# Routing loop of the expert layer: Vector-engine row sums, norm scales, top-two choice and slot assignment split into small steps and interleaved across groups

A Trainium2 kernel in raw Bass, reviewed for correctness before it was run.

## The reference

~~~python
import numpy as np
import jax
import jax.numpy as jnp
def _softmax(x, axis=-1):
    return jax.nn.softmax(x, axis=axis)
def _gelu(x):
    return jax.nn.gelu(x, approximate=True)
def _silu(x):
    return jax.nn.silu(x)
def _sigmoid(x):
    return jax.nn.sigmoid(x)
def _layernorm(x, axis=-1, eps=1e-05):
    m = jnp.mean(x, axis=axis, keepdims=True)
    v = jnp.var(x, axis=axis, keepdims=True)
    return (x - m) / jnp.sqrt(v + eps)
def _scatter_add(tgt, idx, src, axis=0):
    return tgt.at[idx].add(src)
def _segment_sum(src, seg, n):
    return jax.ops.segment_sum(src, seg, n)
kernel_name = 'mk_gps_d1_gnn_r8_8505ab'
def setup_inputs(seed: int=0):
    np.random.seed(seed)
    _w = jnp.asarray
    def _rec_inputs():
        import jax
        import jax.numpy as jnp
        _gk = jax.random.key(seed)
        x = -0.0003929 + 0.9999 * jax.random.normal(jax.random.fold_in(_gk, 1), (6250, 256), jnp.float32)
        src = jax.random.randint(jax.random.fold_in(_gk, 2), (100000,), 0, 6250, jnp.int32)
        dst = jax.random.randint(jax.random.fold_in(_gk, 3), (100000,), 0, 6250, jnp.int32)
        _o = jnp.argsort(dst, stable=True)
        src = src[_o]
        dst = dst[_o]
        edge_weight = 0.00540447 + 1.00226 * jax.random.normal(jax.random.fold_in(_gk, 12), (100000,), jnp.float32)
        return (x, src, dst, edge_weight)
    x, src, dst, edge_weight = _rec_inputs()
    def _L0_gnn_setup():
        import jax, jax.numpy as jnp
        import numpy as np
        from itertools import combinations
        NDIM = 256
        BATCH = 8192
        def _build_mat(rots, idx_i, idx_j, ndim):
            def step(mat, t):
                i, j, theta = t
                c = jnp.cos(theta)
                s = jnp.sin(theta)
                ri = mat[i]
                rj = mat[j]
                mat = mat.at[i].set(c * ri - s * rj)
                mat = mat.at[j].set(s * ri + c * rj)
                return (mat, None)
            mat0 = jnp.eye(ndim, dtype=rots.dtype)
            mat, _ = jax.lax.scan(step, mat0, (idx_i, idx_j, rots))
            return mat.T
        key = jax.random.key(seed)
        k1, k2 = jax.random.split(key)
        pairs = np.array(list(combinations(range(NDIM), 2)), dtype=np.int32)
        return {'x': jax.random.normal(k1, (BATCH, NDIM), dtype=jnp.float32), 'rots': jax.random.normal(k2, (pairs.shape[0],), dtype=jnp.float32), 'idx_i': jnp.asarray(pairs[:, 0]), 'idx_j': jnp.asarray(pairs[:, 1])}
    _L0_gnn_all = _L0_gnn_setup()
    _L0_gnn_in = {k: v for k, v in _L0_gnn_all.items() if k in ()}
    del _L0_gnn_all
    def _L0_mix_setup():
        import jax, jax.numpy as jnp
        import numpy as np
        BN_EPS = 1e-05
        key = jax.random.key(seed)
        ks = jax.random.split(key, 4)
        B, N, D = (8, 1024, 256)
        outD = 256
        s = 1.0 / np.sqrt(D)
        return {'feature': jax.random.normal(ks[0], (B, N, D), dtype=jnp.float32), 'W_qk': jax.random.normal(ks[1], (2, D, D), dtype=jnp.float32) * s, 'b_qk': jnp.zeros((2, D), dtype=jnp.float32), 'W_v': jax.random.normal(ks[2], (D, outD), dtype=jnp.float32) * s, 'b_v': jnp.zeros((outD,), dtype=jnp.float32), 'gamma': jnp.ones((D,), dtype=jnp.float32), 'beta': jnp.zeros((D,), dtype=jnp.float32)}
    _L0_mix_all = _L0_mix_setup()
    _L0_mix_in = {k: v for k, v in _L0_mix_all.items() if k in ('W_qk', 'b_qk', 'W_v', 'b_v', 'gamma', 'beta')}
    del _L0_mix_all
    def _L0_ffn_setup():
        import jax, jax.numpy as jnp
        import numpy as np
        E = 8
        K = 2
        D = 256
        H = 512
        DOUT = 256
        EPS = 1e-05
        key = jax.random.key(seed)
        ks = jax.random.split(key, 9)
        s = 0.02
        return {'x': jax.random.normal(ks[0], (4, 1024, D), jnp.float32), 'gamma': 1.0 + 0.05 * jax.random.normal(ks[1], (D,), jnp.float32), 'beta': 0.05 * jax.random.normal(ks[2], (D,), jnp.float32), 'Wr': 0.01 * jax.random.normal(ks[3], (D, E), jnp.float32), 'br': jnp.zeros((E,), jnp.float32), 'W1': s * jax.random.normal(ks[4], (E, D, H), jnp.float32), 'b1': s * jax.random.normal(ks[5], (E, H), jnp.float32), 'W2': s * jax.random.normal(ks[6], (E, H, DOUT), jnp.float32), 'b2': s * jax.random.normal(ks[7], (E, DOUT), jnp.float32)}
    _L0_ffn_all = _L0_ffn_setup()
    _L0_ffn_in = {k: v for k, v in _L0_ffn_all.items() if k in ('gamma', 'beta', 'Wr', 'br', 'W1', 'b1', 'W2', 'b2')}
    del _L0_ffn_all
    return {'x': x, 'src': src, 'dst': dst, 'edge_weight': edge_weight, 'L0_mix_W_qk': _L0_mix_in['W_qk'], 'L0_mix_b_qk': _L0_mix_in['b_qk'], 'L0_mix_W_v': _L0_mix_in['W_v'], 'L0_mix_b_v': _L0_mix_in['b_v'], 'L0_mix_gamma': _L0_mix_in['gamma'], 'L0_mix_beta': _L0_mix_in['beta'], 'L0_ffn_gamma': _L0_ffn_in['gamma'], 'L0_ffn_beta': _L0_ffn_in['beta'], 'L0_ffn_Wr': _L0_ffn_in['Wr'], 'L0_ffn_br': _L0_ffn_in['br'], 'L0_ffn_W1': _L0_ffn_in['W1'], 'L0_ffn_b1': _L0_ffn_in['b1'], 'L0_ffn_W2': _L0_ffn_in['W2'], 'L0_ffn_b2': _L0_ffn_in['b2']}
def reference(x, src, dst, edge_weight, L0_mix_W_qk, L0_mix_b_qk, L0_mix_W_v, L0_mix_b_v, L0_mix_gamma, L0_mix_beta, L0_ffn_gamma, L0_ffn_beta, L0_ffn_Wr, L0_ffn_br, L0_ffn_W1, L0_ffn_b1, L0_ffn_W2, L0_ffn_b2):
    import jax
    import jax.numpy as jnp
    def _L0_gnn_ref(x, rots, idx_i, idx_j):
        import jax, jax.numpy as jnp
        import numpy as np
        from itertools import combinations
        NDIM = 256
        BATCH = 8192
        def _build_mat(rots, idx_i, idx_j, ndim):
            def step(mat, t):
                i, j, theta = t
                c = jnp.cos(theta)
                s = jnp.sin(theta)
                ri = mat[i]
                rj = mat[j]
                mat = mat.at[i].set(c * ri - s * rj)
                mat = mat.at[j].set(s * ri + c * rj)
                return (mat, None)
            mat0 = jnp.eye(ndim, dtype=rots.dtype)
            mat, _ = jax.lax.scan(step, mat0, (idx_i, idx_j, rots))
            return mat.T
        m = _build_mat(rots, idx_i, idx_j, x.shape[-1])
        return x @ m
    def _L0_mix_ref(feature, W_qk, b_qk, W_v, b_v, gamma, beta):
        import jax, jax.numpy as jnp
        import numpy as np
        BN_EPS = 1e-05
        QK = jnp.einsum('bnd,kde->bkne', feature, W_qk) + b_qk[None, :, None, :]
        value = jnp.einsum('bnd,de->bne', feature, W_v) + b_v
        query = QK[:, 0]
        key = QK[:, 1]
        sm = jax.nn.softmax(key, axis=1)
        lam = jnp.einsum('bnd,bne->bde', sm, value)
        mean = jnp.mean(lam, axis=(0, 2), keepdims=True)
        var = jnp.var(lam, axis=(0, 2), keepdims=True)
        bn = (lam - mean) * jax.lax.rsqrt(var + BN_EPS)
        bn = bn * gamma[None, :, None] + beta[None, :, None]
        return jnp.einsum('bnd,bde->bne', query, bn)
    def _L0_ffn_ref(x, gamma, beta, Wr, br, W1, b1, W2, b2):
        import jax, jax.numpy as jnp
        import numpy as np
        E = 8
        K = 2
        D = 256
        H = 512
        DOUT = 256
        EPS = 1e-05
        mu = jnp.mean(x, axis=-1, keepdims=True)
        var = jnp.mean(jnp.square(x - mu), axis=-1, keepdims=True)
        xn = (x - mu) * jax.lax.rsqrt(var + EPS) * gamma + beta
        logits = jnp.einsum('bsd,de->bse', xn, Wr) + br
        top_vals, top_idx = jax.lax.top_k(logits, K)
        w = jax.nn.softmax(top_vals, axis=-1)
        w_full = jnp.einsum('bsk,bske->bse', w, jax.nn.one_hot(top_idx, E, dtype=w.dtype))
        y = jnp.zeros(x.shape[:-1] + (DOUT,), x.dtype)
        for e in range(E):
            h = jax.nn.gelu(jnp.einsum('bsd,dh->bsh', xn, W1[e]) + b1[e], approximate=False)
            y_e = jnp.einsum('bsh,hd->bsd', h, W2[e]) + b2[e]
            y = y + y_e * w_full[..., e, None]
        return y
    xn = _layernorm(x, axis=-1)
    x = x + _L0_gnn_ref(xn, edge_weight, src, dst) + _L0_mix_ref(xn[None], L0_mix_W_qk, L0_mix_b_qk, L0_mix_W_v, L0_mix_b_v, L0_mix_gamma, L0_mix_beta)[0]
    x = x + _L0_ffn_ref(_layernorm(x, axis=-1)[None], L0_ffn_gamma, L0_ffn_beta, L0_ffn_Wr, L0_ffn_br, L0_ffn_W1, L0_ffn_b1, L0_ffn_W2, L0_ffn_b2)[0]
    return x
_drawn_inputs = setup_inputs
def setup_inputs(seed=0):
    import zlib
    import numpy as np
    out = dict(_drawn_inputs(seed))
    spreads = {'L0_mix_b_qk': (0.0, 0.1),
     'L0_mix_b_v': (0.0, 0.1),
     'L0_mix_gamma': (1.0, 0.2),
     'L0_mix_beta': (0.0, 0.277),
     'L0_ffn_br': (0.0, 0.8)}
    factors = {'edge_weight': 48.496,
     'L0_ffn_gamma': 8.0,
     'L0_ffn_beta': 8.0,
     'L0_ffn_Wr': 8.0,
     'L0_ffn_W1': 8.0,
     'L0_ffn_b1': 59.333,
     'L0_ffn_W2': 8.0,
     'L0_ffn_b2': 64.0}
    for name, (base, spread) in spreads.items():
        noise = np.random.default_rng([zlib.crc32(name.encode()), seed]).standard_normal(out[name].shape)
        drawn = base * np.exp(spread * noise) if base else spread * noise
        out[name] = jnp.asarray(drawn.astype(out[name].dtype))
    for name, factor in factors.items():
        out[name] = (out[name] * factor).astype(out[name].dtype)
    return out
~~~

## The kernel before

This version passed the check below.

Parts that the change does not touch are left out, as marked.

~~~python
from contextlib import ExitStack
import concourse.bass as bass
from concourse import mybir
F32 = mybir.dt.float32
BF16 = mybir.dt.bfloat16
I32 = mybir.dt.int32
U32 = mybir.dt.uint32
ALU = mybir.AluOpType
ACT = mybir.ActivationFunctionType
AX_X = mybir.AxisListType.X
P = 128
PI = 3.141592653589793
MAGIC = 12582912.0
TURN_HI = 6.28125
TURN_MID = 0.0019350051879882812
TURN_LO = 2.0 * PI - TURN_HI - TURN_MID
def gnn_layer(nc, x, src, dst, edge_weight, W_qk, b_qk, W_v, b_v, bn_gamma, bn_beta,
              gamma, beta, Wr, br, W1, b1, W2, b2, out):
    N, D = x.shape
    NE = src.shape[0]
    NX, _, H = W1.shape
    KB = D // P
    NT = (N + P - 1) // P
    FULL = N // P
    TAIL = N - FULL * P
    EPS = 1e-5
    EP = 125
    EL = NE // EP
    EVEN = EP - EP % 16
    BL = 200
    NB = NE // BL
    REC = 4
    HREC = 5
    CAP = P - 2
    G = 3
    HALVES = tuple(tuple(range(h, min(h + 2, G))) for h in range(0, G, 2))
    RAW = G * CAP // 2
    RAWS = (NE + RAW - 1) // RAW
    BK = 16
    PB = EL // BK
    HB = 7
    HL = 80
    HP = HB * EL // HL
    HC = 9
    RC = 33
    NCH = HC + RC
    RB = 11
    PH = HL // BK
    CK = 3
    NGR, HG = NCH // CK, HC // CK
    HK, RK = 16, 10
    HS = HG * HK
    STEPS = HS + (NGR - HG) * RK
    WIDE = 3 * 2
    LEVELS = 6
    NEWT = 2 * LEVELS
    FB = 4
    GRP = 4 * P
    STRIDE = N + P + 22
    PASS = (N + P - 1) // P + NX
    MT = 2 * (PASS + PASS % 2)
    HALF = NX * STRIDE + P
    NR = NX + 1
    TOKEN, MEAN, DEV, GATE = D, D + 1, D + 2, D + 3
    DM = D + 6
    DC = D + 2 * NX + 2
    AVG = D + 2 * NX
    NXF = 4
    QS = FULL // 4 + 1
    LEAST = ((N + P - 1) // P + 1) // 2
    EARLY = 17
    assert NCH % CK == 0 and HC % CK == 0 and HP * HL == HB * EL and HL % BK == 0 and RC == 3 * RB and EP * EL == NE and EL % BL == 0 and TAIL and D == 2 * P and H % P == 0 and MT <= P and 4 <= EARLY < LEAST and 3 * (EARLY - 1) >= NT - 1
    ctx = ExitStack()
    with ctx:
        def sb(name, shape, dt=F32):
            return ctx.enter_context(nc.sbuf_tensor(name, shape, dt))
        def sem(name):
            return ctx.enter_context(nc.semaphore(name))
        def dram(name, shape, dt=F32):
            return nc.dram_tensor(name, shape, dt).ap()
# ... lines 81 to 167 left out
        GT = chunk(G, KB * P)
# ... lines 169 to 207 left out
        RING, RING_P = 6, 4
# ... lines 209 to 218 left out
        AB = table(2, KB, STEPS)
# ... lines 220 to 344 left out
        twin_banks = [ctx.enter_context(nc.psum_tensor(f"banks{i}", [P, 1024], F32)) for i in range(4)]
# ... lines 346 to 352 left out
        S = {}
# ... lines 354 to 367 left out
        def chain(eng, s):
            n = [0]
            def link(ins):
                n[0] += 1
                ins.then_inc(s, 1)
                eng.wait_ge(s, n[0])
            link.n = n
# ... lines 375 to 388 left out
        RANGED, SUMMED, HEAD_SUMMED, TOTALLED, SPLIT, LOW_A, LOW_B, HIGH, HIST_READ, BLOCKS, PAIRED, PAIRS_READ, HEADED, FACTORS, PICKED, PLACED, GAM_IN, SCANNED, CARRIED, RESCALED, SCALED = range(1, 22)
        HEAD_IN, ENDS, HEADS, ANGLES, DIFFERED, CLAMPED, NUMBERS_OUT, PAIR_RECORDS = range(1, 9)
        HIST, BASES, PAIR_SUMS, TURNED, ROW, BACK, TURNED_BACK, OVERS, U_A, U_B, SWAPPED = range(1, 12)
        ROWS_OF, FULL_ROWS, HISTORY, SCALES, FLUSHED = range(1, 6)
        PERF = 6
        LATE_COL = 3584
# ... lines 395 to 405 left out
        SPANS = ((0, HG, 0), (HG, 2 * HG, HS), (2 * HG, NGR, HS + HG * RK))
# ... lines 407 to 428 left out
        def by_block(v, c0, c1, n, parts=EP):
            return v[0:parts, c0:c1].rearrange("p (c a) -> p c a", a=1).broadcast_to([parts, c1 - c0, n])
        def over_tiles(v, nt):
            return v.rearrange("p (a d) -> p a d", a=1).broadcast_to([v.shape[0], nt, v.shape[1]])
        def half_of(q, h):
            return 2 * q - 1 + h if q else 0
        def group(q):
            return (4, P) if q else (1, TAIL)
        def first_tile(q):
            return 4 * (q - 1) if q else FULL
        BATCH = ((FULL, NT), (0, 4), (4, 8), (8, 16), (16, 32), (32, FULL))
# ... lines 440 to 554 left out
        def _(pool):
# ... lines 556 to 567 left out
            nc.gpsimd.memset(reglen[:, :, 0:NX], float(STRIDE)).then_inc(S["const"], 1)
            nc.gpsimd.memset(reglen[:, :, NX:NR], float(P) / 2).then_inc(S["const"], 1)
            nc.gpsimd.memset(ntile[:, :, NX:NR], 0.5).then_inc(S["const"], 1)
            link(nc.gpsimd.memset(walk[:, 0, :], 0.0))
            link(nc.gpsimd.memset(walk[:, 0, 0:NX - 1], 1.0))
# ... lines 573 to 683 left out
            def gather_pairs():
                pool.wait_ge(S["pos_seen"], 1)
                settle(pool)
                TTp(found[:, :], seen[:, 1, :], found[:, :], ALU.add).then_inc(S["found_own"], 1)
                pool.wait_ge(S["found_own"], 1)
                settle(pool)
                TSp(idx[:, 1, :], found[:, :], 0.5, None, ALU.mult).then_inc(S["idx_set"], 1)
                gather_recs(0)
            def gather_steps(k):
                pool.wait_ge(S["flds_own"], k * PERF)
                settle(pool)
                TSp(idx[:, 1, :], rawpos[:, :], float(NE), None, ALU.min).then_inc(S["idx_set"], 1)
                gather_recs(k)
            def gather_rest(b):
# ... lines 698 to 788 left out
            def send_row(t, c):
                r = P if t < FULL else TAIL
                nc.gpsimd.indirect_dma_start(
                    out=send_d, out_offset=bass.IndirectOffsetOnAxis(ap=slot_all[0:r, t, c:c + 1], axis=0),
                    in_=row_all[0:r, t, :], in_offset=None).then_inc(S["next_sent" if c else "top_sent"], 16)
            for q in range(NG12 + 1):
                pool.wait_ge(S["z_ready"], q + 1)
                pool.wait_ge(S["slot_ready"], q + 1)
                for t in range(first_tile(q), min(first_tile(q) + 4, NT)):
                    send_row(t, 0)
# ... lines 799 to 845 left out
        def _(act):
# ... lines 847 to 852 left out
            def norm_rows(q, b):
                W = width(q)
# ... lines 855 to 881 left out
            def turned_exps(q):
                W = width(q)
# ... lines 884 to 890 left out
            def exps(q):
                W = width(q)
# ... lines 893 to 946 left out
            act.wait_ge(S["sines"], 4)
            nc.scalar.activation(h_cos, h_cos, ACT.Sin, bias=small[0:HP, 13:14], scale=-1.0).then_inc(S["sines"], 1)
            nc.scalar.activation(sine, erec[:, :, 3], ACT.Sin).then_inc(S["sines"], 1)
            nc.scalar.activation(cosine, cosine, ACT.Sin, bias=small[0:EP, 13:14], scale=-1.0).then_inc(S["sines"], 2)
            table_of(ACT.Exp)
            end_step(4)
# ... lines 953 to 975 left out
            act.wait_ge(S["sines"], 10)
            nc.scalar.activation(cos_of[:, HC:NCH], cos_of[:, HC:NCH], ACT.Sin, bias=small[:, 13:14], scale=-1.0).then_inc(S["sines"], 1)
            search_in()
            def onehot_rows(c, m):
# ... lines 980 to 985 left out
                act.wait_ge(S["abs_own"], m)
                nc.scalar.activation(onehot[:, c % RING, :], onehot[:, c % RING, :], ACT.Relu, bias=1.0, scale=-1.0).then_inc(S["onehot_ok"], 1)
            for c in range(NCH):
                if not by_vector(c):
# ... lines 990 to 1010 left out
            def inverse_so_far(k):
                act.wait_ge(S["Y_done"], k * NEWT + (2 * LEVELS))
                nc.scalar.activation(Jt[:, :, :], Yt[:, :, :], ACT.Copy).then_inc(S["Jt_own"], 1)
            def scaled(k, which, gs):
                act.wait_ge(S["Ot_ready" if which else "Rt_ready"], k + 1)
                if which == 0:
# ... lines 1017 to 1058 left out
            def norms(q, nt=4, r=P):
                act.wait_ge(S["std_need"], q + 1)
                at = first_tile(q)
                dev = row_all[0:r, at:at + nt, DEV]
# ... lines 1063 to 1066 left out
                act.wait_ge(S["squared"], q + 1)
                nc.scalar.activation(dev, dev, ACT.Sqrt, bias=eps_sq[0:r, :], scale=(1.0 + EPS) / D).then_inc(S["std_done"], 1)
            def normed(q, nt=4, r=P):
                act.wait_ge(S["scl_ready"], q + 1)
# ... lines 1071 to 1073 left out
                last.then_inc(S["z_ready"], 1)
            norms(0, *group(0))
            for q in range(NG12 + 1):
                if q < NG12:
                    norms(q + 1, *group(q + 1))
                normed(q, *group(q))
            act.wait_ge(S["ends_ready"], 1)
            for e in range(NX // 2, NX):
# ... lines 1082 to 1085 left out
            def moe_in(i, b):
                act.wait_ge(S["xmT_psum"], i + 1)
                for kb in range(KB):
                    last = nc.scalar.activation(xmT[b][:, kb * P:(kb + 1) * P], bank[b][:, kb * P:(kb + 1) * P], ACT.Identity,
                                                bias=bet_c[:, kb:kb + 1], scale=gam_c[:, kb:kb + 1])
                last.then_inc(S["xmT_done"], 1)
            def moe_gelu(i, b):
# ... lines 1093 to 1121 left out
        def _(dve):
            link = chain(dve, S["dve"])
            TT, TS, STT = nc.vector.tensor_tensor, nc.vector.tensor_scalar, nc.vector.scalar_tensor_tensor
            link(nc.vector.memset(mv[:, :, :], 0.0))
            link(nc.vector.memset(Mrot[:, :, :], 0.0))
            own = chain(dve, S["dve_own"])
            def row_stats(loaded, lo, hi):
                dve.wait_ge(S[loaded], 16)
                for t in range(lo, hi):
                    last = nc.vector.bn_stats(stats[:, t, :], x_all[:, t, :])
                own(last)
                for t in range(lo, hi):
                    last = nc.vector.bn_aggr(mv[:, t, :], stats[:, t, :])
                return last
            def tail_stats():
                dve.wait_ge(S["xld_tail"], 32)
                own(nc.vector.bn_stats(stats[0:TAIL, FULL, :], x_all[0:TAIL, FULL, :]))
                return nc.vector.bn_aggr(mv[0:TAIL, FULL, :], stats[0:TAIL, FULL, :])
            def scales(i):
                dve.wait_ge(S["act"], i + 1)
                t0, t1 = BATCH[i]
                own(nc.vector.reciprocal(rstd[:, t0:t1], stdv[:, t0:t1]))
                STT(nmr[:, t0:t1], mv[:, t0:t1, 0], -1.0, rstd[:, t0:t1], ALU.mult, ALU.mult).then_inc(S["rstd_ready"], 1)
            tail_stats().then_inc(S["xstats_ok"], 1)
# ... lines 1146 to 1153 left out
            PERM = 2
            def maxima(q):
                W = width(q)
                now, was = top_key[q % 2], top_key[(q + 1) % 2]
                dve.wait_ge(S["keys_psum"], q + 1)
                nc.vector.reduce_max(grp_m[:, :], twin_banks[1][:, :].rearrange("p (b n) -> p b n", b=KB)[:, :, 0:W], AX_X).then_inc(S["dve"], 1)
                dve.wait_ge(S["dve"], base + q * PERM + 1)
                for kb in range(KB):
                    last = STT(now[:, kb:kb + 1], grp_m[:, kb:kb + 1], bk_c[:, kb:kb + 1], was[:, kb:kb + 1], ALU.add, ALU.max)
                last.then_inc(S["dve"], 1)
                dve.wait_ge(S["dve"], base + q * PERM + 2)
                at_least(dve, S["exp_done"], q)
                STT(dm[:, :], was[:, :], 1.0, now[:, :], ALU.mult, ALU.subtract)
                STT(ebias[:, :], bk_c[:, :], 1.0, now[:, :], ALU.mult, ALU.subtract).then_inc(S["ebias_ready"], 1)
            def weighted_sum(q):
                dve.wait_ge(S["mix_psum"], q + 1)
# ... lines 1170 to 1173 left out
            def mix_step(q):
# ... lines 1175 to 1178 left out
                if q + 1 <= NG12:
                    maxima(q + 1)
            el = own
            def count_rest():
                dve.wait_ge(S["edges"], 96)
# ... lines 1184 to 1188 left out
            def count_head():
                dve.wait_ge(S["edge_pool"], HEAD_IN)
                TT(h_lo, h_i, h_j, ALU.min)
                el(TT(h_hi, h_i, h_j, ALU.max))
                TT(h_same, h_lo, h_hi, ALU.is_equal)
                el(TS(h_pair, h_hi, D - 0.5, None, ALU.is_lt))
# ... lines 1195 to 1218 left out
            def hist_columns(h):
                TT(hist_lo[h], by_block(ends_lo, h * half_c, (h + 1) * half_c, P), over_tiles(col16[0:EP, 0:P], half_c), ALU.is_equal).then_inc(S["edge_dve"], 1)
            def hist_rows():
                for h in range(2):
                    TT(hist_hi[h], by_block(ends_hi16, h * half_c, (h + 1) * half_c, RC), over_tiles(col16[0:EP, 0:RC], half_c), ALU.is_equal)
                TT(head_lo, by_block(ends_lo, PB, PB + PH, P, HP), over_tiles(col16[0:HP, 0:P], PH), ALU.is_equal)
                TT(head_hi, by_block(ends_hi16, PB, PB + PH, HC, HP), over_tiles(col16[0:HP, 0:HC], PH), ALU.is_equal).then_inc(S["edge_dve"], 1)
            def take_hist():
                dve.wait_ge(S["edge_pe"], HIST)
# ... lines 1228 to 1261 left out
            def take_pairs():
# ... lines 1263 to 1267 left out
                el(TS(bad[:, 4:5], sums3[:, 2:3], 0.5, None, ALU.is_gt))
                el(nc.vector.tensor_reduce(bad[:, 0:1], bad[:, 1:5], AX_X, ALU.add))
            def pair_factors():
                dve.wait_ge(S["sines"], 9)
                el(STT(both_f, differ, 0.0, sine, ALU.is_equal, ALU.mult))
                TT(rec[:, :, 2], both_f, cosine, ALU.add).then_inc(S["edge_dve"], 1)
            def pick(n, ev, width, marks, past, mask, picked, words):
# ... lines 1275 to 1277 left out
                el(TT(picked, ev.rearrange("p c l w -> p c w l"),
                      mask.rearrange("p c (a l) -> p c a l", a=1).broadcast_to([P, n, width, BK]), ALU.mult))
                el(nc.vector.tensor_reduce(words, picked, AX_X, ALU.add))
            def pick_rest(b):
                at = slice(b * RB, (b + 1) * RB)
                dve.wait_ge(S[f"ev{b}"], 16 * RB)
                pick(RB, events_r[:, at, :].rearrange("p c (l w) -> p c l w", w=REC), REC, slots[:, HC + b * RB:HC + (b + 1) * RB], past_r, mask_r, picked_r, words_r[:, at, :])
                if b == 2:
                    dve.sem_inc(S["edge_dve"], 1)
            def pick_head():
                dve.wait_ge(S["ev3"], 16 * HC)
                pick(HC, events_h.rearrange("p c (l w) -> p c l w", w=HREC), HREC, slots[:, 0:HC], past_h, mask_h, picked_h, words_h)
            head, rest = slice(0, HC), slice(HC, NCH)
            def event_rows():
                for part, w in ((head, words_h), (rest, words_r)):
                    TS(valid[:, part], w[:, :, 0], 0.5, None, ALU.is_gt)
                    TT(ahead_by[:, part], w[:, :, 0], slots[:, part], ALU.subtract)
                for into, i in ((w_lo, 1), (w_hi, 2), (a_of, 3), (b_of, 4)):
                    nc.vector.tensor_copy(into[:, head], words_h[:, :, i])
                TT(less_of[:, rest], words_r[:, :, 1], words_r[:, :, 2], ALU.is_lt)
                TT(w_lo[:, rest], words_r[:, :, 1], words_r[:, :, 2], ALU.min)
                el(TT(w_hi[:, rest], words_r[:, :, 1], words_r[:, :, 2], ALU.max))
                TT(span, w_hi, w_lo, ALU.subtract)
                TT(same, w_hi, w_lo, ALU.is_equal)
# ... lines 1302 to 1312 left out
                TS(not_t, t_of, -1.0, 1.0, ALU.mult, ALU.add)
                el(nc.vector.tensor_reduce(bad[:, 6:7], is_pair[:, rest], AX_X, ALU.add))
                dve.sem_inc(S["edge_dve"], 1)
            def event_factors():
# ... lines 1317 to 1392 left out
            HITS, LATEST, PARTS, PER = 1, 2, 3, 3
            def done(k, i, ins):
                ins.then_inc(S["hits_own"], 1)
                dve.wait_ge(S["hits_own"], k * PER + i)
            def take_fields(k):
# ... lines 1398 to 1409 left out
            def find_latest(k):
                done(k, LATEST, nc.vector.tensor_reduce(pos.rearrange("p a g -> p (a g)"), hits[:, :, :], AX_X, ALU.max))
            def mark_latest(k):
                TT(seenat[:, :, :], col1[:, :].rearrange("p (a n) -> p a n", a=1).broadcast_to([P, 2 * G, P]),
# ... lines 1414 to 1444 left out
            def factor(k, lv):
                for hf, gs in enumerate(HALVES):
                    dve.wait_ge(S["o1_psum"], k * NEWT + (2 * lv + hf + 1))
                    w = P - reach(lv)
                    TT(Wc[:, gs[0]:gs[-1] + 1, 0:w], o1[hf][:, 0:len(gs), 0:w], over_tiles(ident2[:, 0:w], len(gs)),
                       ALU.add).then_inc(S["W_done"], 1)
            def targets_rows(k):
# ... lines 1452 to 1484 left out
            def place_events(c):
                K = ranks_of(c // CK)
                dve.wait_ge(S["rank_own"], c + 1)
                if c >= RING_P:
                    dve.wait_ge(S["T_psum"], c - RING_P + 1)
                STT(placed[:, c % RING_P, 2:2 + WIDE * K].rearrange("p (w k) -> p w k", w=WIDE), over_tiles(col0[:, 0:K], WIDE), rank[:, c:c + 1],
                    parts[:, c, :].rearrange("p (w a) -> p w a", a=1).broadcast_to([P, WIDE, K]), ALU.is_equal, ALU.mult).then_inc(S["placed_ok"], 1)
            def build_composites():
                tl = el
                dve.wait_ge(S["T_psum"], NCH)
                for span in SPANS:
# ... lines 1496 to 1498 left out
                    for w in range(2):
                        last = nc.vector.tensor_reduce(AB[:, w, :, s0:s0 + (g1 - g0) * K].rearrange("p b (g k) -> p b g k", k=K),
                                                       view[:, :, :, 2 + 3 * K * w:2 + 3 * K * (w + 1)].rearrange("p b g (t k) -> p b g k t", t=3), AX_X, ALU.add)
                tl(last)
                A, Bv = AB[:, 0], AB[:, 1]
                TS(over[:, :, 0:HG], cells[:, :, 0:HG], HK + 0.5, None, ALU.is_gt)
                tl(TS(over[:, :, HG:NGR], cells[:, :, HG:NGR], RK + 0.5, None, ALU.is_gt))
                nc.vector.tensor_reduce(bad[:, 5:6], over.rearrange("p b g -> p (b g)"), AX_X, ALU.add).then_inc(S["pair_dve"], 1)
                nc.vector.memset(hist3[:, :, 0, 0], 1.0)
                nc.vector.memset(hist3[:, :, 1, 0], 0.0)
# ... lines 1509 to 1522 left out
                dve.wait_ge(S["edge_pe"], OVERS)
                tl(nc.vector.tensor_reduce(bad[:, 7:8], bank[6][:, 0:KB], AX_X, ALU.add))
                tl(TT(bad[:, 7:8], bad[:, 7:8], bad[:, 0:1], ALU.add))
                tl(TS(bad[:, 8:9], bad[:, 7:8], 0.5, None, ALU.is_gt))
                TS(n_groups_i[:, :], bad[0:1, 8:9], float(RAWS), 1.0, ALU.mult, ALU.add).then_inc(S["ngroups"], 1)
                for h, gs in enumerate(HALVES):
# ... lines 1529 to 1532 left out
                    tl(TT(got[:, 0:m], u[:, :, 0:2, :], eqk[:, 0:m].rearrange("p g (a k) -> p g a k", a=1).broadcast_to([P, m, 2, HS]), ALU.mult))
                    tl(nc.vector.tensor_reduce(ab[:, at, :], got[:, 0:m], AX_X, ALU.add))
                dve.sem_inc(S["pair_dve"], 1)
                TT(mixab[:, 0, :], cs, ab[:, :, 1], ALU.mult)
# ... lines 1537 to 1607 left out
            with loop(dve, 0, n) as k:
# ... lines 1609 to 1632 left out
                first_guess(k1)
            link = own
            dve.wait_ge(S["wload"], 16 * 10)
            for kb in range(KB):
                last = TS(wrg[:, kb, :], wr_s[:, kb, :], gam_c[:, kb:kb + 1], None, ALU.mult)
            last.then_inc(S["wrg_ok"], 1)
            link(nc.vector.reciprocal(rsum[:, :], gsum[:, :, QS - 1]))
            dve.wait_ge(S["mix_acc"], NG12 + 1)
            for kb in range(KB):
                last = TS(Pacc[:, kb, :], Pacc[:, kb, :], rsum[:, kb:kb + 1], None, ALU.mult)
            link(last)
            dve.sem_inc(S["pn_ok"], 1)
            pl = own
            pl(nc.vector.memset(comb[:, :, AVG:DC], 0.0))
            pl(nc.vector.memset(addparts[:, :], 0.0))
# ... lines 1648 to 1666 left out
            dve.wait_ge(S["act"], 7)
            link(nc.vector.reciprocal(small[:, 8:10], small[:, 4:6]))
            link(TT(small[:, 8:10], small[:, 8:10], bng_c[:, :], ALU.mult))
            for kb in range(KB):
                last = TS(lam[:, kb, :], lam[:, kb, :], mvl[:, kb, 0:1], small[:, 8 + kb:9 + kb], ALU.subtract, ALU.mult)
            link(last)
            for kb in range(KB):
                last = TS(bn[:, kb, :], lam[:, kb, :], bnb_c[:, kb:kb + 1], None, ALU.add)
            link(last)
            dve.sem_inc(S["bn_ok"], 1)
            apply_m(n, 2)
            dve.wait_ge(S["M_done"], n * G + (G + 1))
            for kb in range(KB):
                last = TS(Mrot[:, kb, :], Mrot[:, kb, :], flush[:, 0, kb:kb + 1], None, ALU.mult)
            link(last)
            link(TT(Mrot[:, :, D - 1], Mrot[:, :, D - 1], flush[:, 1, :], ALU.add))
            dve.sem_inc(S["M_done"], 1)
            dve.wait_ge(S["pe"], 4)
            pl(nc.vector.tensor_copy(add_c[:, :], bank[3][:, 2 * NX:2 * NX + KB]))
            for kb in range(KB):
                last = STT(comb[:, kb, D + NX:AVG], bank[3][:, 0:NX], -1.0 / D, wrg[:, kb, :], ALU.mult, ALU.add)
            pl(last)
            dve.sem_inc(S["setup_own"], 1)
            pl(TT(brB[:, :], bank[3][:, NX:2 * NX], brB[:, :], ALU.add))
            pl(nc.vector.tensor_copy(addrow[:, 0:D], bank[2][:, 0:D]))
            pl(nc.vector.tensor_reduce(addrow[:, AVG:AVG + 1], addrow[:, 0:D], AX_X, ALU.add))
            pl(TS(addrow[:, AVG:AVG + 1], addrow[:, AVG:AVG + 1], 1.0 / D, None, ALU.mult))
            dve.wait_ge(S["pe"], 6)
            nc.vector.tensor_copy(addrow[:, D:D + NX], bank[7][:, 0:NX]).then_inc(S["addrow_ok"], 1)
            dve.wait_ge(S["recs_in"], n * (16 * G) + 3 * 16 * G)
            dve.wait_ge(S["flds_ready"], n + 2)
            dve.wait_ge(S["Y_ready"], n + 1)
            dve.wait_ge(S["pe"], 7)
            TT(turned0, bank[1].rearrange("p (a b) -> p a b", a=KB), Mrot[:, :, :], ALU.add).then_inc(S["combT_ok"], 1)
            dve.wait_ge(S["comb_pe"], 1)
            dve.wait_ge(S["comb_moved"], 1)
            TT(comb[:, :, 0:D], comb[:, :, 0:D], TB.rearrange("p (a b) -> p a b", a=KB), ALU.add).then_inc(S["comb_dve"], 1)
            dve.wait_ge(S["comb_dve"], 1)
            nc.vector.tensor_reduce(csum[:, :], comb[:, :, 0:D], AX_X, ALU.add).then_inc(S["comb_dve"], 1)
            dve.wait_ge(S["comb_dve"], 2)
            TS(comb[:, :, AVG], csum[:, :], 1.0 / D, None, ALU.mult)
            dve.wait_ge(S["comb_pe"], 2)
            nc.vector.tensor_copy(comb[:, :, D:D + NX], bank[6][:, 0:KB * NX].rearrange("p (a e) -> p a e", a=KB)).then_inc(S["comb_dve"], 1)
            nc.vector.memset(ohb[:, :, :], 0.0)
            nc.vector.memset(topd[:, :], 0.0)
            xl = own
            xl(nc.vector.memset(row_all[:, :, D:DM], 0.0))
            xl(nc.vector.tensor_copy(row_all[:, :, TOKEN], tokall[:, :]))
            dve.wait_ge(S["tables"], 1)
            def sum_rows(q, nt=4, r=P):
                b, at = q % 2, first_tile(q)
                halves = range((nt + 1) // 2)
                dve.wait_ge(S[f"xt{b}"], (q // 2) * 16 + 16)
                for h in halves:
                    m = min(2, nt - 2 * h)
                    dve.wait_ge(S["x2_psum"], half_of(q, h) + 1)
                    ps = sums[half_of(q, h) % 3]
                    TT(raw[0:r, b, 2 * h:2 * h + m, :], ps[0:r, 0:m, D + NX:AVG],
                       stdv[0:r, at + 2 * h:at + 2 * h + m].rearrange("p (t a) -> p t a", a=1).broadcast_to([r, m, NX]), ALU.mult)
                    TT(row_all[0:r, at + 2 * h:at + 2 * h + m, 0:D], ps[0:r, 0:m, 0:D], xt[b][0:r, 2 * h:2 * h + m, :], ALU.add)
                    last = TT(row_all[0:r, at + 2 * h:at + 2 * h + m, MEAN], ps[0:r, 0:m, AVG], mv[0:r, at + 2 * h:at + 2 * h + m, 0], ALU.add)
                xl(last)
                dve.sem_inc(S["std_need"], 1)
                for h in halves:
                    m = min(2, nt - 2 * h)
                    TT(raw[0:r, b, 2 * h:2 * h + m, :], raw[0:r, b, 2 * h:2 * h + m, :], sums[half_of(q, h) % 3][0:r, 0:m, D:D + NX],
                       ALU.add).then_inc(S["x2_done"], 1)
            def norm_scales(q, nt=4, r=P):
                dve.wait_ge(S["std_done"], q + 1)
                if q > 1:
                    dve.wait_ge(S["z_ready"], q - 1)
                xl(nc.vector.reciprocal(scl[0:r, q % 2, 0:nt], row_all[0:r, first_tile(q):first_tile(q) + nt, DEV]))
                STT(shift[0:r, q % 2, 0:nt], row_all[0:r, first_tile(q):first_tile(q) + nt, MEAN], -1.0, scl[0:r, q % 2, 0:nt], ALU.mult, ALU.mult)\
                    .then_inc(S["scl_ready"], 1)
            def choose(q, nt=4, r=P):
                v = raw[0:r, q % 2, 0:nt, :]
                xl(TT(lg[0:r, 0:nt, :], v, scl[0:r, q % 2, 0:nt].rearrange("p (t a) -> p t a", a=1).broadcast_to([r, nt, NX]), ALU.mult))
                xl(TT(lg[0:r, 0:nt, :], lg[0:r, 0:nt, :], over_tiles(brB[0:r, :], nt), ALU.add))
                for t in range(nt):
                    last = nc.vector.max(top[0:r, t, :], lg[0:r, t, :])
                xl(last)
                for t in range(nt):
                    last = nc.vector.max_index(topi[0:r, t, :], top[0:r, t, :], lg[0:r, t, :])
                xl(last)
                TT(topd[0:r, first_tile(q):first_tile(q) + nt], top[0:r, 0:nt, 1], top[0:r, 0:nt, 0], ALU.subtract)
                for c in range(2):
                    last = TT(ohb[0:r, 0:nt, c * NR:(c + 1) * NR], over_tiles(col0[0:r, 0:NR], nt),
                              topi[0:r, 0:nt, c:c + 1].broadcast_to([r, nt, NR]), ALU.is_equal)
                xl(last)
                dve.sem_inc(S["msk_ready"], 1)
            def place_rows(q, nt=4, r=P):
                dve.wait_ge(S["rank_psum"], q + 1)
                xl(TT(slot18[0:r, 0:nt, :], bank[6][0:r, 0:nt * 2 * NR].rearrange("p (t e) -> p t e", t=nt),
                      over_tiles(base18[0:r, :], nt), ALU.add))
                TT(base18[:, :], bank[6][:, 4 * 2 * NR:5 * 2 * NR], base18[:, :], ALU.add)
                xl(TT(sel[0:r, 0:nt, :], ohb[0:r, 0:nt, :], slot18[0:r, 0:nt, :], ALU.mult))
                xl(nc.vector.tensor_reduce(slotf[0:r, 0:nt, :].rearrange("p t c -> p (t c)"),
                                           sel[0:r, 0:nt, :].rearrange("p t (c e) -> p (t c) e", c=2), AX_X, ALU.add))
                nc.vector.tensor_copy(slot_all[0:r, first_tile(q):first_tile(q) + nt, :], slotf[0:r, 0:nt, :]).then_inc(S["slot_ready"], 1)
            sum_rows(0, *group(0))
            for q in range(NG12 + 1):
                if q < NG12:
                    sum_rows(q + 1, *group(q + 1))
                norm_scales(q, *group(q))
                if q > 0:
                    place_rows(q - 1, *group(q - 1))
                choose(q, *group(q))
            dve.sem_inc(S["wexp_need"], 1)
            place_rows(NG12, *group(NG12))
            tl = own
            regs = 2 * NR - 1
            tl(TT(upto[:, :], base18[:, :], start18[:, :], ALU.subtract))
            nc.vector.tensor_copy(ends_i[:, :], base18[0:1, :]).then_inc(S["ends_ready"], 1)
            tl(TS(upto[:, :], upto[:, :], 1.0 / P, MAGIC, ALU.mult, ALU.add))
            tl(TS(ntile[:, :, 0:NX], upto[:, :].rearrange("p (c e) -> p c e", c=2)[:, :, 0:NX], -MAGIC, None, ALU.add))
            tl(nc.vector.tensor_reduce(tiles12[:, :], ntile[:, :, :], AX_X, ALU.add))
            tl(TS(pairs12[:, :], tiles12[:, :], 0.5, MAGIC, ALU.mult, ALU.add))
            tl(TS(pairs12[:, :], pairs12[:, :], -MAGIC, None, ALU.add))
            tl(STT(ntile[:, :, NX], pairs12[:, :], 2.0, tiles12[:, :], ALU.mult, ALU.subtract))
            flat = ntile[:, :, :].rearrange("p c e -> p (c e)")
            STT(walk[:, 1, 0:regs], flat[:, 0:regs], -float(P), reglen[:, :, :].rearrange("p c e -> p (c e)")[:, 0:regs], ALU.mult, ALU.add)
            tl(nc.vector.tensor_tensor_scan(upto[:, :], ones[:, 0:2 * NR], flat, 0.0, ALU.mult, ALU.add))
            tl(TS(past[:, :], upto[:, :], prow[:, :], None, ALU.is_le))
            tl(TT(walk[:, :, 0:regs], walk[:, :, 0:regs], over_tiles(past[:, 0:regs], 2), ALU.mult))
            nc.vector.tensor_reduce(entry[:, :], walk[:, :, :], AX_X, ALU.add).then_inc(S["entry_ready"], 1)
            tl(STT(padd[:, :], pmul[:, 0, :], pairs12[0:1, 0:1], padd[:, :], ALU.mult, ALU.add))
            STT(pairs_i[:, :], pmul[:, 1, :], pairs12[0:1, 1:2], padd[:, :], ALU.mult, ALU.add)
            dve.wait_ge(S["entry_psum"], 1)
            tl(nc.vector.tensor_copy(ttab[:, :, :], bank[4][0:1, 0:2 * P].rearrange("p (c n) -> p c n", c=2)[:, :, 0:MT]))
            dve.sem_inc(S["tiles_ready"], 1)
            def make_gates():
                dve.wait_ge(S["wexp_done"], 1)
                dve.wait_ge(S["top_sent"], 16 * NT)
                w_a, w_b = row_all[:, :, GATE], row_all[:, :, GATE + 1]
                tl(TS(topd[:, :], wexp[:, :], 1.0, None, ALU.add))
                tl(nc.vector.reciprocal(w_a, topd[:, :]))
                tl(TT(w_b, w_a, wexp[:, :], ALU.mult))
                dve.sem_inc(S["gates_ok"], 1)
            dve.wait_ge(S["bias_loaded"], 16)
            dve.wait_ge(S["w_loaded"], 16 * 2 * NX)
            def expert_of(i):
                return dve.value_load(ttab[0:1, 0, bass.ds(i, 1)], min_val=0, max_val=NX - 1)
            def destinations(i, b, uses):
                dve.wait_ge(S[f"xm{b}"], uses * 16 + 16)
                nc.vector.tensor_copy(get_now[b][:, :], xm[b][:, TOKEN:TOKEN + 1]).then_inc(S["dest_ready"], 1)
            def numbers_back(i, b, k):
                dve.wait_ge(S["dest_ready"], i + 1)
                at_least(dve, S[f"ysc{b}"], k * 16)
                nc.vector.tensor_copy(dest_now[b][:, :], get_now[b][:, :]).then_inc(S["back_own"], 1)
                dve.wait_ge(S["back_own"], i + 1)
            def row_again(i, b, uses):
                dve.wait_ge(S[f"xm{b}"], uses * 16 + 16)
                TS(rebuilt[b], xm[b][:, 0:D], xm[b][:, DEV:DEV + 1], xm[b][:, MEAN:MEAN + 1], ALU.mult, ALU.add)
                nc.vector.tensor_copy(gates[b][:, :], xm[b][:, GATE:GATE + 2]).then_inc(S["u_done"], 1)
            def expert_columns(i, b):
                e = expert_of(i)
                at_least(dve, S["h_psum"], (i - 1) * 2)
# ... lines 1824 to 1883 left out
        def _(pe):
# ... lines 1885 to 1887 left out
            def turn_in(q, b):
                W = width(q)
# ... lines 1890 to 1895 left out
            def keys(q):
                W = width(q)
# ... lines 1898 to 1904 left out
            def turn_exps(q):
                W = width(q)
# ... lines 1907 to 1912 left out
            def weigh(q, b):
                W = width(q)
# ... lines 1915 to 1927 left out
            def histogram():
# ... lines 1929 to 1934 left out
                last.then_inc(S["edge_pe"], 1)
            def bases():
                pe.wait_ge(S["edge_dve"], HIST_READ)
                mm(misc[:, 2 * P:2 * P + NCH], tri[:, :], counted[:, :], start=True, stop=False)
# ... lines 1939 to 1979 left out
            for q in range(NG12 - 2):
                mix_step(q, q % 3)
                if q == 3:
                    bases()
            def spread_targets(k):
                pe.wait_ge(S["flds_ready"], k + 1)
# ... lines 1986 to 2029 left out
            def residual(k, lv):
                for hf in range(2):
# ... lines 2032 to 2038 left out
                    L = LmI if lv < LEVELS - 1 else Lleft
# ... lines 2040 to 2192 left out
            def sum_pe(q, h):
                nt, r = group(q)
                j = half_of(q, h)
                if j > 2:
                    pe.wait_ge(S["x2_done"], j - 2)
                for t in range(2 * h, min(2 * h + 2, nt)):
                    into = sums[j % 3][0:r, t % 2, :]
                    mm(into, onesb[0:96, 0:r], addparts[:, :], start=True, stop=False)
                    for kb in range(KB):
                        at = (first_tile(q) + t) * P
                        last = mm(into, xnT[:, kb, at:at + r], comb[:, kb, :], start=False, stop=(kb == KB - 1))
                last.then_inc(S["x2_psum"], 1)
            def rank_pe(q):
                pe.wait_ge(S["msk_ready"], q + 1)
                mm(bank[6][:, 0:5 * 2 * NR], trib[:, :], ohb[:, :, :].rearrange("p t e -> p (t e)"), start=True, stop=False)
                for t in range(4):
                    last = mm(bank[6][:, (t + 1) * 2 * NR:5 * 2 * NR].rearrange("p (t e) -> p t e", e=2 * NR), onesb[:, :],
                              ohb[:, t:t + 1, :].broadcast_to([P, 4 - t, 2 * NR]), start=False, stop=(t == 3))
                last.then_inc(S["rank_psum"], 1)
            sum_pe(0, 0)
            sum_pe(1, 0)
# ... lines 2214 to 2270 left out
_INS = ["x", "src", "dst", "edge_weight", "L0_mix_W_qk", "L0_mix_b_qk", "L0_mix_W_v", "L0_mix_b_v", "L0_mix_gamma",
        "L0_mix_beta", "L0_ffn_gamma", "L0_ffn_beta", "L0_ffn_Wr", "L0_ffn_br", "L0_ffn_W1", "L0_ffn_b1",
        "L0_ffn_W2", "L0_ffn_b2"]
def kernel(**inputs):
# ... lines 2275 to 2280 left out
    for name in _INS:
        a = _np.ascontiguousarray(inputs[name])
        arrays[f"in_{name}_dram"] = a
        args.append(nc.dram_tensor(f"in_{name}_dram", a.shape, _mybir.dt.from_np(a.dtype), kind="ExternalInput").ap())
    out = nc.dram_tensor("out_0_dram", inputs["x"].shape, _mybir.dt.from_np(_np.dtype("float32")), kind="ExternalOutput")
# ... lines 2286 to 2289 left out
~~~

## The change

The Vector engine's per-group loop for the second norm and expert routing used to wait after nearly every instruction. The change cuts `sum_rows`, `norm_scales`, `choose` and `place_rows` into short steps and interleaves slot placement of group q-1 with scaling and choosing of group q. Each step then waits for a producer issued some instructions earlier. A `mark`/`after_own` pair records the `dve_own` count of each named producer, and several handoffs to other engines move onto the producing instruction itself.

~~~diff
--- before.py
+++ after.py
@@ -1712,70 +1712,109 @@
             xl = own
             xl(nc.vector.memset(row_all[:, :, D:DM], 0.0))
             xl(nc.vector.tensor_copy(row_all[:, :, TOKEN], tokall[:, :]))
             dve.wait_ge(S["tables"], 1)
+            at_own = {}
+            def mark(name, ins):
+                own.n[0] += 1
+                ins.then_inc(S["dve_own"], 1)
+                at_own[name] = own.n[0]
+            def after_own(name):
+                dve.wait_ge(S["dve_own"], at_own[name])
             def sum_rows(q, nt=4, r=P):
                 b, at = q % 2, first_tile(q)
-                halves = range((nt + 1) // 2)
                 dve.wait_ge(S[f"xt{b}"], (q // 2) * 16 + 16)
-                for h in halves:
+                for h in range((nt + 1) // 2):
                     m = min(2, nt - 2 * h)
                     dve.wait_ge(S["x2_psum"], half_of(q, h) + 1)
                     ps = sums[half_of(q, h) % 3]
                     TT(raw[0:r, b, 2 * h:2 * h + m, :], ps[0:r, 0:m, D + NX:AVG],
                        stdv[0:r, at + 2 * h:at + 2 * h + m].rearrange("p (t a) -> p t a", a=1).broadcast_to([r, m, NX]), ALU.mult)
                     TT(row_all[0:r, at + 2 * h:at + 2 * h + m, 0:D], ps[0:r, 0:m, 0:D], xt[b][0:r, 2 * h:2 * h + m, :], ALU.add)
                     last = TT(row_all[0:r, at + 2 * h:at + 2 * h + m, MEAN], ps[0:r, 0:m, AVG], mv[0:r, at + 2 * h:at + 2 * h + m, 0], ALU.add)
-                xl(last)
-                dve.sem_inc(S["std_need"], 1)
-                for h in halves:
+                last.then_inc(S["std_need"], 1)
+            def raw_logits(q, nt=4, r=P):
+                b = q % 2
+                dve.wait_ge(S["std_need"], q + 1)
+                for h in range((nt + 1) // 2):
                     m = min(2, nt - 2 * h)
                     TT(raw[0:r, b, 2 * h:2 * h + m, :], raw[0:r, b, 2 * h:2 * h + m, :], sums[half_of(q, h) % 3][0:r, 0:m, D:D + NX],
                        ALU.add).then_inc(S["x2_done"], 1)
-            def norm_scales(q, nt=4, r=P):
+            def invert(q, nt=4, r=P):
                 dve.wait_ge(S["std_done"], q + 1)
                 if q > 1:
                     dve.wait_ge(S["z_ready"], q - 1)
-                xl(nc.vector.reciprocal(scl[0:r, q % 2, 0:nt], row_all[0:r, first_tile(q):first_tile(q) + nt, DEV]))
+                mark("scale", nc.vector.reciprocal(scl[0:r, q % 2, 0:nt], row_all[0:r, first_tile(q):first_tile(q) + nt, DEV]))
+            def shifts(q, nt=4, r=P):
+                after_own("scale")
                 STT(shift[0:r, q % 2, 0:nt], row_all[0:r, first_tile(q):first_tile(q) + nt, MEAN], -1.0, scl[0:r, q % 2, 0:nt], ALU.mult, ALU.mult)\
                     .then_inc(S["scl_ready"], 1)
-            def choose(q, nt=4, r=P):
-                v = raw[0:r, q % 2, 0:nt, :]
-                xl(TT(lg[0:r, 0:nt, :], v, scl[0:r, q % 2, 0:nt].rearrange("p (t a) -> p t a", a=1).broadcast_to([r, nt, NX]), ALU.mult))
-                xl(TT(lg[0:r, 0:nt, :], lg[0:r, 0:nt, :], over_tiles(brB[0:r, :], nt), ALU.add))
+            def slots_of_ranks(q, nt=4, r=P):
+                dve.wait_ge(S["rank_psum"], q + 1)
+                mark("slots", TT(slot18[0:r, 0:nt, :], bank[6][0:r, 0:nt * 2 * NR].rearrange("p (t e) -> p t e", t=nt),
+                                 over_tiles(base18[0:r, :], nt), ALU.add))
+                mark("bases", TT(base18[:, :], bank[6][:, 4 * 2 * NR:5 * 2 * NR], base18[:, :], ALU.add))
+            def own_slots(q, nt=4, r=P):
+                after_own("slots")
+                mark("chosen", TT(sel[0:r, 0:nt, :], ohb[0:r, 0:nt, :], slot18[0:r, 0:nt, :], ALU.mult))
+            def add_slots(q, nt=4, r=P):
+                after_own("chosen")
+                mark("summed", nc.vector.tensor_reduce(slotf[0:r, 0:nt, :].rearrange("p t c -> p (t c)"),
+                                                       sel[0:r, 0:nt, :].rearrange("p t (c e) -> p (t c) e", c=2), AX_X, ALU.add))
+            def give_slots(q, nt=4, r=P):
+                after_own("summed")
+                nc.vector.tensor_copy(slot_all[0:r, first_tile(q):first_tile(q) + nt, :], slotf[0:r, 0:nt, :]).then_inc(S["slot_ready"], 1)
+            def scale_logits(q, nt=4, r=P):
+                after_own("scale")
+                mark("scaled", TT(lg[0:r, 0:nt, :], raw[0:r, q % 2, 0:nt, :], scl[0:r, q % 2, 0:nt].rearrange("p (t a) -> p t a", a=1).broadcast_to([r, nt, NX]), ALU.mult))
+            def add_biases(q, nt=4, r=P):
+                after_own("scaled")
+                mark("logits", TT(lg[0:r, 0:nt, :], lg[0:r, 0:nt, :], over_tiles(brB[0:r, :], nt), ALU.add))
+            def two_best(q, nt=4, r=P):
+                after_own("logits")
                 for t in range(nt):
-                    last = nc.vector.max(top[0:r, t, :], lg[0:r, t, :])
-                xl(last)
+                    mark(("best", t), nc.vector.max(top[0:r, t, :], lg[0:r, t, :]))
                 for t in range(nt):
+                    after_own(("best", min(t + 1, nt - 1)))
                     last = nc.vector.max_index(topi[0:r, t, :], top[0:r, t, :], lg[0:r, t, :])
-                xl(last)
+                mark("found", last)
                 TT(topd[0:r, first_tile(q):first_tile(q) + nt], top[0:r, 0:nt, 1], top[0:r, 0:nt, 0], ALU.subtract)
+            def choices(q, nt=4, r=P):
+                after_own("found")
                 for c in range(2):
                     last = TT(ohb[0:r, 0:nt, c * NR:(c + 1) * NR], over_tiles(col0[0:r, 0:NR], nt),
                               topi[0:r, 0:nt, c:c + 1].broadcast_to([r, nt, NR]), ALU.is_equal)
-                xl(last)
-                dve.sem_inc(S["msk_ready"], 1)
-            def place_rows(q, nt=4, r=P):
-                dve.wait_ge(S["rank_psum"], q + 1)
-                xl(TT(slot18[0:r, 0:nt, :], bank[6][0:r, 0:nt * 2 * NR].rearrange("p (t e) -> p t e", t=nt),
-                      over_tiles(base18[0:r, :], nt), ALU.add))
-                TT(base18[:, :], bank[6][:, 4 * 2 * NR:5 * 2 * NR], base18[:, :], ALU.add)
-                xl(TT(sel[0:r, 0:nt, :], ohb[0:r, 0:nt, :], slot18[0:r, 0:nt, :], ALU.mult))
-                xl(nc.vector.tensor_reduce(slotf[0:r, 0:nt, :].rearrange("p t c -> p (t c)"),
-                                           sel[0:r, 0:nt, :].rearrange("p t (c e) -> p (t c) e", c=2), AX_X, ALU.add))
-                nc.vector.tensor_copy(slot_all[0:r, first_tile(q):first_tile(q) + nt, :], slotf[0:r, 0:nt, :]).then_inc(S["slot_ready"], 1)
+                last.then_inc(S["msk_ready"], 1)
             sum_rows(0, *group(0))
+            raw_logits(0, *group(0))
             for q in range(NG12 + 1):
+                now, before_it, next_ = group(q), group(q - 1), group(q + 1)
                 if q < NG12:
-                    sum_rows(q + 1, *group(q + 1))
-                norm_scales(q, *group(q))
+                    sum_rows(q + 1, *next_)
                 if q > 0:
-                    place_rows(q - 1, *group(q - 1))
-                choose(q, *group(q))
+                    slots_of_ranks(q - 1, *before_it)
+                invert(q, *now)
+                if q < NG12:
+                    raw_logits(q + 1, *next_)
+                if q > 0:
+                    own_slots(q - 1, *before_it)
+                shifts(q, *now)
+                scale_logits(q, *now)
+                if q > 0:
+                    add_slots(q - 1, *before_it)
+                add_biases(q, *now)
+                if q > 0:
+                    give_slots(q - 1, *before_it)
+                two_best(q, *now)
+                choices(q, *now)
             dve.sem_inc(S["wexp_need"], 1)
-            place_rows(NG12, *group(NG12))
+            slots_of_ranks(NG12, *group(NG12))
+            own_slots(NG12, *group(NG12))
+            add_slots(NG12, *group(NG12))
+            give_slots(NG12, *group(NG12))
             tl = own
             regs = 2 * NR - 1
+            after_own("bases")
             tl(TT(upto[:, :], base18[:, :], start18[:, :], ALU.subtract))
             nc.vector.tensor_copy(ends_i[:, :], base18[0:1, :]).then_inc(S["ends_ready"], 1)
             tl(TS(upto[:, :], upto[:, :], 1.0 / P, MAGIC, ALU.mult, ALU.add))
             tl(TS(ntile[:, :, 0:NX], upto[:, :].rearrange("p (c e) -> p c e", c=2)[:, :, 0:NX], -MAGIC, None, ALU.add))
~~~

## The check

The check is the build for the chip, then a run in the instruction-level simulator with its race detector on. The run must end, and the outputs must be finite and agree with the reference within bounds. The ways it can end:

A. it passes
B. a data race: two accesses to the same memory (SBUF, PSUM or DRAM) that nothing orders, a PSUM bank conflict among them
C. a semaphore race: a wait that different increments can meet, or an increment or clear that is not ordered with a wait and can change what the wait sees
D. deadlock or hang: instructions wait on each other for ever, whether the build finds the cycle, the simulator stops, or the run times out
E. NaN or inf turns up in an output or on the way
F. wrong values: finite, but they differ from the reference by more than the check allows
G. a read of memory that was never written or still holds another tile's data, or an access out of bounds
H. the build refuses the kernel: no space, an operand or instruction that the hardware rules do not allow, or a check of the builder such as low-precision accumulation
I. the chip stops the program with an error

## The review, before the run

**Own-semaphore counts.** `mark` advances the same `own.n[0]` that `xl`/`tl` use, so later links stay aligned. Only the Vector engine adds to `dve_own`, and its instructions complete in order. An iteration marks slots, bases, scale, chosen, scaled, summed, logits, best×4, found. Reused names are always re-marked before they are read. With `nt=1`, `min(t + 1, nt - 1)` gives key 0, which exists.

**raw.** `raw_logits(q)` waits `std_need >= q+1`, set by the last instruction of `sum_rows(q)`, so the in-place add sees finished products. `scale_logits(q)` reads raw behind `after_own("scale")`. For q=0 that mark follows `raw_logits(0)`. For q>0, earlier waits already cover it. Overwriting in `sum_rows(q+1)` follows the awaited "scaled" of q-1.

**sums in PSUM.** `sum_pe` waits `x2_done >= j-2`. `raw_logits` still increments in order 0, 1, 2, …, after all reads of that half.

**Deadlock.** `raw_logits(q+1)` now follows the waits for `rank_psum >= q` and `std_done >= q+1`.
- After `raw_logits(q)`, `x2_done` is 2q+1. That admits `sum_pe(q+1,1)` (needs 2q) and `sum_pe(q+2,0)` (needs 2q+1).
- Only `sum_pe(q+2,1)` needs 2q+2. It would have to precede `rank_pe(q-1)` on TensorE to close a cycle. The remaining order is not shown, but the prologue `sum_pe(0, 0)`, `sum_pe(1, 0)` suggests one half ahead.
- ScalarE's `norms(q)` needs `sum_rows(q)` and `shifts(q-2)`, both from earlier trips.

**ohb and bank 6.** `own_slots(q-1)` has no mark for ohb, but `rank_psum >= q` implies `msk_ready >= q`, hence `choices(q-1)` finished. `choices(q)` overwrites ohb after that rank wait and after "chosen". `rank_pe(q)` rewrites bank 6 only after `msk_ready`, which follows both bank-6 reads.

**scl and shift.** `z_ready >= q-1` protects the two-deep buffers from ScalarE. `shifts` waits for the reciprocal before raising `scl_ready`.

**lg, top, topi, sel, slotf, slot18.** RAW edges are covered by "scaled", "logits", "best", "found", "chosen", "summed" and "slots". Reuse one trip later falls behind a later awaited mark.

**Handoffs on the instruction.** `std_need` and `msk_ready` now hang on the last instruction. The passing code already used this pattern, for example `last.then_inc(S["wrg_ok"], 1)`.

**topd.** This place is doubtful. The old loop ended with an awaited link before `dve.sem_inc(S["wexp_need"], 1)`. Now the final `topd` subtraction follows "found", and no wait covers it before that increment. By the Trainium skill's PSUM page, a standalone sequencer increment can fire while engine work is still in flight. The exp must run on ScalarE. There, the code immediately after the `normed` loop is `act.wait_ge(S["ends_ready"], 1)`. That increment comes from a Vector copy well after `topd` and behind awaited marks. Any exp of `topd` after it is therefore ordered. The exp line itself is hidden, but no visible place precedes that wait.

**base18.** This place deserves the least trust. "slots" reads base18, and "bases" overwrites it next with no wait; formerly a link stood between them. It is a write-after-read on one in-order engine. The skill's VectorE page warns about same-engine read-after-write, and describes the next operation as starting after the pipe drains. The earlier read should therefore be over. Only a detector that rejects same-engine WAR would object. The next read of base18 follows "chosen", which is later than "bases". The final use has `after_own("bases")`.

**Numerics, shapes, space.** Expressions and operands are the same as before, and nothing is newly allocated. `group(-1)` and `group(13)` are computed but unused. Interleaving would matter if lg/top aliased sel/slotf, but nothing visible suggests that.

Chances: A 0.79, B 0.12, C 0.02, D 0.04, E 0.00, F 0.02, G 0.005, H 0.005, I 0.00.

Forecast: A.

## The result

The version failed with a data race.

~~~text
RaceCondition: Single-core race (core 0)
WRITE(base18) without proper synchronization with prior op READ(base18) which is DVE instruction #640, but this WRITE is only synchronized with DVE instructions through #633.
Prior Instruction I-3957 : DVE TensorTensor wait:S[s_rank_psum]>=1 out=[dt.float32@slot18_set:[[72, 106], [1, 18]]] in=[dt.float32@banks3_set:[[1024, 106], [1, 18]], dt.float32@base18_set:[[18, 106], [1, 18]]] op=AluOpType.add  update:S[s_dve_own]++1
Current Instruction I-3958 : DVE TensorTensor out=[dt.float32@base18_set:[[18, 128], [1, 18]]] in=[dt.float32@banks3_set+72:[[1024, 128], [1, 18]], dt.float32@base18_set:[[18, 128], [1, 18]]] op=AluOpType.add  update:S[s_dve_own]++1
~~~

## The repair

A later version passed the same check. Against the failing version:

~~~diff
--- before.py
+++ after.py
@@ -1746,21 +1746,21 @@
                 mark("scale", nc.vector.reciprocal(scl[0:r, q % 2, 0:nt], row_all[0:r, first_tile(q):first_tile(q) + nt, DEV]))
             def shifts(q, nt=4, r=P):
                 after_own("scale")
                 STT(shift[0:r, q % 2, 0:nt], row_all[0:r, first_tile(q):first_tile(q) + nt, MEAN], -1.0, scl[0:r, q % 2, 0:nt], ALU.mult, ALU.mult)\
                     .then_inc(S["scl_ready"], 1)
             def slots_of_ranks(q, nt=4, r=P):
                 dve.wait_ge(S["rank_psum"], q + 1)
                 mark("slots", TT(slot18[0:r, 0:nt, :], bank[6][0:r, 0:nt * 2 * NR].rearrange("p (t e) -> p t e", t=nt),
                                  over_tiles(base18[0:r, :], nt), ALU.add))
-                mark("bases", TT(base18[:, :], bank[6][:, 4 * 2 * NR:5 * 2 * NR], base18[:, :], ALU.add))
             def own_slots(q, nt=4, r=P):
                 after_own("slots")
+                mark("bases", TT(base18[:, :], bank[6][:, 4 * 2 * NR:5 * 2 * NR], base18[:, :], ALU.add))
                 mark("chosen", TT(sel[0:r, 0:nt, :], ohb[0:r, 0:nt, :], slot18[0:r, 0:nt, :], ALU.mult))
             def add_slots(q, nt=4, r=P):
                 after_own("chosen")
                 mark("summed", nc.vector.tensor_reduce(slotf[0:r, 0:nt, :].rearrange("p t c -> p (t c)"),
                                                        sel[0:r, 0:nt, :].rearrange("p t (c e) -> p (t c) e", c=2), AX_X, ALU.add))
             def give_slots(q, nt=4, r=P):
                 after_own("summed")
                 nc.vector.tensor_copy(slot_all[0:r, first_tile(q):first_tile(q) + nt, :], slotf[0:r, 0:nt, :]).then_inc(S["slot_ready"], 1)
             def scale_logits(q, nt=4, r=P):
~~~

## Why

The fault lies in two neighbouring lines of `slots_of_ranks`. The first, `mark("slots", TT(slot18[0:r, 0:nt, :], ... over_tiles(base18[0:r, :], nt), ALU.add))`, reads `base18`. The second, `mark("bases", TT(base18[:, :], ... base18[:, :], ALU.add))`, overwrites it.

`mark` only adds an increment of `dve_own` and records the count. Unlike `xl`, it does not wait. The passing version had `xl(TT(slot18...` followed by the `base18` update, and the wait inside `xl` stood between the read and the write. Splitting `place_rows` moved that wait to `after_own("slots")` at the head of `own_slots`. That is the right place for the reader of `slot18`, but it comes after the `base18` write.

The message fits this. I-3957 waits for `S[s_rank_psum]>=1`, so its argument `q` is 0. Its 106 partitions are `TAIL` (6250 − 48 × 128). `slots_of_ranks(0, ...)` is called in loop trip q = 1, right after `sum_rows(2, ...)`. I-3958 is the `bases` update, and its printed form has no wait.

The number #633 can be counted out if the tool numbers only the compute instructions. `sum_rows(2)` issues two halves of three instructions, which are #634 to #639, and `slots` is #640. Then #633 is the last `TT` of `choices(0)`, the one that raises `msk_ready`. The wait on `rank_psum` reaches back to it, because `rank_pe(0)` waits `S["msk_ready"], q + 1`. Nothing later on the Vector engine has been waited for, so the read in #640 is unordered against the write that follows. The checker does not accept program order on the Vector engine as order between one compute instruction's read and a later one's write.

The repair moves the `mark("bases", ...)` line out of `slots_of_ranks` and puts it in `own_slots`, directly after `after_own("slots")`. That wait needs the `dve_own` count of the `slots` instruction, so the read of `base18` is complete before the write issues. This is a real semaphore order, not a way around the check. It adds no new wait. `invert` and, when q < NG12, `raw_logits(q + 1)` stand between `slots` and that wait in each trip of the loop from q = 1 on.

The move keeps the other orders:
- `bases` still precedes "chosen", and `add_slots` waits for "chosen". The next trip's reads of `base18` and the last `after_own("bases")` therefore remain covered.
- The second read of `bank[6]` still ends before `choices(q)` raises `msk_ready`, which `rank_pe(q)` needs before it rewrites the bank.

The repair touches nothing else. The split of `raw_logits`, the increments put on instructions for `std_need` and `msk_ready`, the per-tile "best" marks and the unlinked `topd` subtraction all stand unchanged in the version that passed. They played no part in this failure.

What stays open is whether the chip could ever let the write overtake the read. What stays open is whether later trips would be flagged in the same way: the run shows the checker's objection on the first such pair only.

## On a chip

Nothing shown establishes harm on a chip: the Trainium skill's VectorE page reports stale data for a same-engine read after a write with no semaphore, but no measurement of a write overtaking an earlier instruction's read. Both instructions sit next to each other in one in-order queue, so this may be an objection of the checker alone. If the write did overtake the read, `slot18` would take wrong bases and rows would go to wrong slots.

## The review in hindsight

The review found the exact pair and named it as least trusted: "'slots' reads base18, and 'bases' overwrites it next with no wait; formerly a link stood between them." It still forecast A and gave B 0.12.

The step that went wrong is to rest on "The earlier read should therefore be over." The next sentence, "Only a detector that rejects same-engine WAR would object.", was right, but it was given too little weight. The check has the race detector on, so its demand is the one that counts. The detector's leniency was assumed.

The hardware argument was also thinner than stated. The VectorE page says the drain is not a data-visibility fence, and that an operation which is not held starts earlier.

The review was inconsistent as well. For `lg`, `top`, `sel` and the rest it closed reuse with "Reuse one trip later falls behind a later awaited mark", treating a same-engine write after a read as needing a wait. It then waived that test for `base18`. Applying it there, with `mark` known not to wait, would have given the race.

The clearances of `topd`, `ohb`, `raw`, the bank reuse and the deadlock order were right for this check, as the repaired run shows.

## What to carry to other kernels

When a helper that increments and waits is split into a mark and a later wait, list every hazard the old wait covered, including a write that follows a read on the same engine. A wait moved down to the consumer of a result no longer protects an input that the next instruction overwrites. The simulator's race detector wants a wait or an explicit drain between such a read and write even on one in-order engine like the Vector engine. Where an accumulator is read and then updated, see whether the update can move behind a wait that already covers the read, as here, and check that its later readers and any reuse of its other inputs are still ordered after it.
